# A change to a kernel

A Trainium2 kernel in raw Bass. Each change is traced through the code before it is run; then its result is given, and at the end why.

## The inputs

From the reference program:

~~~python
kernel_name = 'mk_conv_attn_hybrid_d2_conv_nchw512_r4_2ff3ba'
~~~

The reference program's inputs, by name, type and shape:

~~~text
x: float32 [16, 128, 32, 32]
L0_conv_width: float32 []
L0_conv_damp: float32 []
L1_attn_W_q: float32 [128, 128]
L1_attn_W_k: float32 [128, 128]
L1_attn_W_v: float32 [128, 128]
L1_attn_W_out: float32 [128, 128]
L1_ffn_gfc1_w: float32 [128, 128]
L1_ffn_gfc1_b: float32 [128]
L1_ffn_gfc2_w: float32 [8, 128]
L1_ffn_gfc2_b: float32 [8]
L1_ffn_W1: float32 [512, 128]
L1_ffn_b1: float32 [512]
L1_ffn_W2: float32 [128, 512]
L1_ffn_b2: float32 [128]
L1_ffn_ln_g: float32 [128]
L1_ffn_ln_b: float32 [128]
L1_ffn_tv_W1: float32 [8, 512, 128]
L1_ffn_tv_b1: float32 [8, 512]
L1_ffn_tv_W2: float32 [8, 128, 512]
L1_ffn_tv_b2: float32 [8, 128]
L1_ffn_tv_ln_g: float32 [8, 128]
L1_ffn_tv_ln_b: float32 [8, 128]
~~~

## The kernel

This version passes the check below. Parts that the changes do not touch are left out, as marked.

~~~python
from contextlib import ExitStack
import numpy as np
import concourse.bass as bass
from concourse import mybir
F32 = mybir.dt.float32
F16 = mybir.dt.float16
BF16 = mybir.dt.bfloat16
ALU = mybir.AluOpType
ACT = mybir.ActivationFunctionType
AX = mybir.AxisListType
B, C, T = 16, 128, 1024
P = 128
TILES = T // P
NT = B * TILES
HALF = 4
NHALF = NT // HALF
NH, DH = 8, 16
VW = DH + 1
NP = NH // 2
F, E = 512, 8
FC = F // P
# ... lines 22 to 25 left out
GB = 8
NG = B // GB
# ... lines 28 to 34 left out
TENSOR_ORDER = [("state", 3), ("scores", 4), ("turn_out", 6), ("conv", 0), ("values", 5), ("out_project", 6),
                ("project", 0), ("gate", 13)]
SCALAR_ORDER = [("normalise", 10), ("relu_qk", 2), ("split_x", 0), ("tv_hi", 0), ("read_t1", 7), ("gate_relu", 14),
# ... lines 38 to 43 left out
SYNC_ORDER = [("turn_z", 10), ("turn", 2), ("load_x", 3), ("load_tv", 3), ("store", 8)]
FFN_TENSOR_ORDER = [("up_0", 0), ("up_3", 0), ("up_1", 0), ("down_0", 1), ("down_1", 1), ("down_2", 1),
                    ("down_3", 1), ("up_2", 0), ("turn", 3)]
FFN_SCALAR_ORDER = [("hidden_3", 0), ("hidden_1", 0), ("hidden_hi_0", 0), ("hidden_0", 0), ("normalise", 2),
                    ("hidden_2", 0), ("hidden_hi_2", 0), ("finish", 3)]
FFN_VECTOR_ORDER = [("copy_b1", 0), ("stats", 2), ("hidden_lo_0", 1), ("hidden_lo_2", 1), ("add_up", 3),
                    ("mean_var", 2), ("add_eps", 2), ("hidden_hi_1", 0), ("copy_w2", 0), ("shift", 2),
                    ("hidden_hi_3", 0), ("hidden_lo_1", 0), ("hidden_lo_3", 0)]
FFN_GPSIMD_ORDER = [("rsqrt", 2), ("gain", 2)]
# ... lines 53 to 56 left out
_COLS = [("cas", P), ("ident", P), ("maskneg", P), ("blk", 2 * VW), ("delta", FI), ("delta2", FI),
         ("onehot", B), ("pos", 1), ("fmask", 1), ("nodc", 1), ("lncoef", P), ("mhalf", HALF)]
# ... lines 59 to 64 left out
def shape_constants():
# ... lines 66 to 84 left out
    merge = 0.03
    co = np.zeros((P, P), np.float32)
    co[:E] = merge
    co[E] = 1 - E * merge
    put("lncoef", co)
    put("mhalf", np.full((P, HALF), -0.5))
    return k
def build(nc, d):
    top = ExitStack()
    with top:
        def sb(ctx, name, shape, dt=F32):
            return ctx.enter_context(nc.sbuf_tensor(name, shape, dt))
        def sem(name):
            return top.enter_context(nc.semaphore(name))
# ... lines 99 to 103 left out
        onehoth = sb(top, "onehot_f16", [P, B], F16)
        delta2h = sb(top, "delta2_f16", [P, GB, FI], F16)
# ... lines 106 to 153 left out
        with ExitStack() as su:
            xf = sb(early, "x_f32", [P, 2, HALF * P])
# ... lines 156 to 172 left out
            pa = su.enter_context(nc.psum_tensor("setup_psum", [P, 8, 512], F32))
            SQ = ["L1_attn_W_q", "L1_attn_W_k", "L1_attn_W_v", "L1_attn_W_out", "L1_ffn_gfc1_w"]
            with nc.Block() as block:
                @block.sync
                def _(sp):
# ... lines 178 to 182 left out
                    for hf in range(2):
                        sp.dma_start(xf[:, hf, :], d["x"][0:P, hf * HALF * P:(hf + 1) * HALF * P])\
# ... lines 185 to 201 left out
                def _(dve):
# ... lines 203 to 226 left out
                    nc.vector.tensor_copy(onehoth[:, :], kcol("onehot"))
                    nc.vector.tensor_copy(delta2h[:, :, :],
                                          kcol("delta2").unsqueeze(1).broadcast_to([P, GB, FI]))
# ... lines 230 to 266 left out
                def _(act):
# ... lines 268 to 270 left out
                    nc.scalar.activation(w2s[:, :].rearrange("p (a c) -> p a c", c=P),
                                         kc[:, COL["cas"][0]:COL["cas"][1]].unsqueeze(1).broadcast_to([P, DO * F // P, P]),
# ... lines 273 to 280 left out
                    nc.scalar.activation(gf2rep[:, :, :], gf2T[:, :].unsqueeze(2).broadcast_to([P, E, FI]), ACT.Copy)
                @block.tensor
                def _(pe):
# ... lines 284 to 287 left out
                    for i in range(5):
                        last = nc.tensor.transpose(pa[:, 2 + i // 4, (i % 4) * 128:(i % 4) * 128 + 128], wsq[:, i, :],
                                                   ident)
                    last.then_inc(s_wtr, 1)
# ... lines 292 to 303 left out
        with early, ExitStack() as pa_:
            xh = sb(pa_, "x_hi", [P, 2, HALF * P], F16)
            xl = sb(pa_, "x_lo", [P, 2, HALF * P], F16)
# ... lines 307 to 323 left out
            p_a = pa_.enter_context(nc.psum_tensor("p_a", [P, NH * P], F32))
            p_o = pa_.enter_context(nc.psum_tensor("p_o", [P, 512], F32))
# ... lines 326 to 342 left out
            def at_least(eng, s, value):
                if not isinstance(value, int) or value > 0:
                    eng.wait_ge(s, value)
            def batch(stages, b):
                for slot in range(TILES):
                    for k, stage_ in stages:
                        d, t = divmod(slot - k, TILES)
                        if isinstance(b, int) and not 0 <= b + d < B:
                            continue
                        stage_(b + d, t)
            def run(eng, order, stages):
                stages = [(skew, stages[name]) for name, skew in order]
                for b in range(2):
                    batch(stages, b)
                with eng.Fori(2, B) as b:
                    batch(stages, b)
                for b in range(B, B + 2):
                    batch(stages, b)
            def cap(n):
                return min(n, NT) if isinstance(n, int) else n
            with nc.Block() as block:
                @block.sync
                def _(sp):
                    def load_x(b, t):
                        if t % HALF or isinstance(b, int) and b + 1 == B:
                            return
                        hf = t // HALF
                        sp.wait_ge(ones_set, 1)
                        sp.wait_ge(xl_ready, TILES // 2 * b + 2 * (hf + 1))
                        sp.dma_start(xf[:, hf, :], d["x"][bass.ds((b + 1) * P, P), hf * HALF * P:(hf + 1) * HALF * P])\
                            .then_inc(x_loaded[hf], 16)
                    def turn(b, t):
                        n = TILES * b + t
                        parts, used = (n + 1, n - 3) if isinstance(n, int) else (sp.to_reg(n + 1), sp.to_reg(n - 3))
# ... lines 377 to 382 left out
                    def turn_z(b, t):
                        n = TILES * b + t
                        parts = n + 1 if isinstance(n, int) else sp.to_reg(n + 1)
                        sp.wait_ge(ones_set, 1)
                        sp.wait_ge(zlo_ready, parts)
                        sp.dma_start_transpose(zz[:, :, bass.ds(n * P, P)],
                                               zp[:, t % 4, :, :].rearrange("p w c -> p (w c)"))\
                            .then_inc(z_turned[t % 4], 16)
                    def load_tv(b, t):
                        if t != 1 or isinstance(b, int) and b + 1 == B:
# ... lines 393 to 396 left out
                    def tv_rows(b):
                        for i, src in enumerate((d["L1_ffn_tv_W1"].rearrange("e (i o) d -> (e i) (o d)", i=FI),
                                                 d["L1_ffn_tv_W2"].rearrange("e (i o) f -> (e i) (o f)", i=FI))):
                            sp.dma_start(tvs[:, i, :], src[:, bass.ds(b * TVW, TVW)]).then_inc(tv_loaded, 16)
                    def store(b, t):
                        if t % 2 == 0:
                            return
                        pair = t // 2
                        hf, i = pair // 2, pair % 2
                        sp.wait_ge(ones_set, 1)
                        sp.wait_ge(t1_ready, TILES * b + 2 * (pair + 1))
                        sp.dma_start(d["t1"][bass.ds((2 * b + hf) * P, P), 2 * C * i:2 * C * (i + 1)],
                                     yt[:, 2 * pair:2 * pair + 2, :].rearrange("p a c -> p (a c)"))\
                            .then_inc(t1_stored[pair], 16)
                    tv_rows(0)
                    stages = {"load_x": load_x, "load_tv": load_tv, "store": store, "turn": turn, "turn_z": turn_z}
                    stages = [(skew, stages[name]) for name, skew in SYNC_ORDER]
                    batch(stages, 0)
                    for part, (done, src) in enumerate(((s_bhi, bwh), (s_blo, bwl))):
                        sp.wait_ge(done, 1)
                        sp.dma_start(d["base_parts"][part].rearrange("i p w -> p i w"), src[:, :, :])\
# ... lines 418 to 420 left out
                    for i, rows in enumerate((w1s, w2s)):
                        for part in range(2):
                            sp.dma_start(rows[part * FI:(part + 1) * FI, :],
                                         d["base_parts"][part, i].rearrange("(a r) w -> a (r w)", a=FI))\
                                .then_inc(base_placed, 16)
                    batch(stages, 1)
                    with sp.Fori(2, B - 1) as b:
                        batch(stages, b)
                    for b in range(B - 1, B + 2):
                        batch(stages, b)
# ... lines 431 to 433 left out
                def _(pe):
# ... lines 435 to 437 left out
                    def bank_read(stage, n):
                        uses = [u for u in banks if stage in u][0]
                        order = [name for name, _ in TENSOR_ORDER if name in uses]
                        previous = order[order.index(stage) - 1]
                        assert 2 * TILES - dict(TENSOR_ORDER)[stage] - before(stage, previous) + 1 > 0
                        if isinstance(n, int):
# ... lines 444 to 449 left out
                    def conv(b, t):
                        n = TILES * b + t
                        hf, j = t // HALF, t % HALF
# ... lines 453 to 460 left out
                    def project(b, t):
                        n = TILES * b + t
                        hf, j = t // HALF, t % HALF
# ... lines 464 to 472 left out
                    def state(b, t):
# ... lines 474 to 480 left out
                        if n == 0 if isinstance(n, int) else False:
# ... lines 482 to 487 left out
                        for h in range(NH):
                            e, kk = h % 2, pk[:, t % 4, 1, h, :]
                            o = sbank[64 * e:64 * e + 64, h // 2, e * VW:e * VW + DH]
                            last = mm(o, kk, vp[:, t, h, VW:VW + DH], start=False, stop=True, skip_group_check=True)
                        last.then_inc(su_done, 1)
                    def scores(b, t):
                        n = TILES * b + t
                        for eo in range(2):
                            at_least(pe, ahi_ready[eo], n)
                            at_least(pe, alo_ready[eo], n)
                            mm(p_a[:, eo * 512:(eo + 1) * 512], identb[:, :],
                               maskb[:, :].unsqueeze(1).broadcast_to([P, NP, P]),
                               start=True, stop=False, skip_group_check=True)
                        pe.wait_ge(qk_turned[t % 4], 32 * b + 16 * (t // 4 + 1))
                        for a in range(NP):
                            for eo in range(2):
                                r, c0 = 64 * eo, eo * 512 + a * P
                                last = mm(p_a[:, c0:c0 + P],
                                          qkT[r:r + 64, t % 4, 1, a, :], qkT[r:r + 64, t % 4, 0, a, :],
                                          start=False, stop=True, skip_group_check=True)
                                if a == NP - 1:
                                    last.then_inc(sc_done[eo], 1)
                    def values(b, t):
# ... lines 511 to 517 left out
                        for h in range(NH):
# ... lines 519 to 524 left out
                            last = mm(num[:, h, :], lo, vp[:, t, h, 0:VW], start=False, stop=True,
                                      skip_group_check=True)
                        if t:
                            for a in range(NP):
                                for part in range(2):
                                    last = mm(p_o[:, 2 * VW * a:2 * VW * (a + 1)], qkT[:, t % 4, 0, a, :],
                                              sp2[:, (t - 1) % 4, part, a, :], start=False, stop=True,
                                              skip_group_check=True)
                        last.then_inc(av_done, 1)
# ... lines 534 to 538 left out
                    def out_project(b, t):
                        n = TILES * b + t
                        hf, j = t // HALF, t % HALF
# ... lines 542 to 548 left out
                    def gate(b, t):
# ... lines 550 to 553 left out
                        hi, lo = zh[:, bass.ds(n * P, P)], zl[:, bass.ds(n * P, P)]
# ... lines 555 to 559 left out
                    run(pe, TENSOR_ORDER, {"conv": conv, "project": project, "state": state,
# ... lines 561 to 564 left out
                def _(act):
                    def split_x(b, t):
# ... lines 567 to 569 left out
                        hf, j = t // HALF, t % HALF
# ... lines 571 to 575 left out
                    def tv_hi(b, t):
# ... lines 577 to 580 left out
                        nc.scalar.activation(tv[0][:, :, bass.ds(b * TVW, TVW)], tvs[:, :, :], ACT.Copy, scale=WS)\
# ... lines 582 to 614 left out
                    def scores_hi(eo):
                        def stage_(b, t):
                            n = TILES * b + t
                            at_least(act, av_done, n - 1)
                            act.wait_ge(sc_done[eo], n + 1)
                            cols = slice(eo * 512, (eo + 1) * 512)
                            nc.scalar.activation(ah[:, t % 2, cols], p_a[:, cols], ACT.Relu).then_inc(ahi_ready[eo], 1)
                        return stage_
# ... lines 623 to 629 left out
                    def normalise(b, t):
# ... lines 631 to 635 left out
                    def gate_relu(b, t):
                        n = TILES * b + t
                        if isinstance(n, int) and n == 0:
# ... lines 639 to 641 left out
                        nc.scalar.activation(gjunk[:, :], p_m2[:, P:2 * P], ACT.Relu, bias=gf1b[:, 0:1], scale=1.0 / WS,
                                             accum_out=ghs[:, bass.ds(n, 1)]).then_inc(gate_ready, 1)
                    run(act, SCALAR_ORDER, {"tv_hi": tv_hi, "split_x": split_x, "read_t1": read_t1, "v_hi": v_hi,
                        "exp_qk": exp_qk, "relu_qk": relu_qk,
                        "scores_hi_0": scores_hi(0), "scores_hi_1": scores_hi(1),
                        "copy_out": copy_out, "normalise": normalise, "state_hi": state_hi, "gate_relu": gate_relu})
                @block.vector
                def _(dve):
# ... lines 650 to 653 left out
                    def mean_var1(b, t):
                        n = TILES * b + t
                        upto = n + 1 if isinstance(n, int) else dve.to_reg(n + 1)
# ... lines 657 to 659 left out
                    def tv_lo(b, t):
# ... lines 661 to 663 left out
                        cols = bass.ds(b * TVW, TVW)
# ... lines 665 to 704 left out
                    def scores_lo(eo):
                        def stage_(b, t):
                            n = TILES * b + t
                            at_least(dve, av_done, n - 1)
                            dve.wait_ge(ahi_ready[eo], n + 1)
                            cols = slice(eo * 512, (eo + 1) * 512)
                            nc.vector.scalar_tensor_tensor(al[:, t % 2, cols], p_a[:, cols], 0.0, ah[:, t % 2, cols],
                                                           ALU.max, ALU.subtract).then_inc(alo_ready[eo], 1)
                        return stage_
# ... lines 714 to 722 left out
                    def divide(b, t):
# ... lines 724 to 726 left out
                        nc.vector.tensor_tensor(o_[:, t % 2, :].rearrange("p (h i) -> p h i", i=DH), num[:, :, 0:DH],
                                                dn[:, t % 2, 1, :].unsqueeze(2).broadcast_to([P, NH, DH]), ALU.mult)\
# ... lines 729 to 733 left out
                    def mean_var2(b, t):
                        n = TILES * b + t
                        upto = n + 1 if isinstance(n, int) else dve.to_reg(n + 1)
# ... lines 737 to 740 left out
                    run(dve, VECTOR_ORDER, {"tv_lo": tv_lo, "stats1": stats1, "mean_var1": mean_var1, "v_lo": v_lo,
# ... lines 742 to 746 left out
                def _(pool):
# ... lines 748 to 758 left out
                    def qk_hi(w, done):
                        def stage_(b, t):
                            n = TILES * b + t
                            made, used = (n + 1, n - 3) if isinstance(n, int) else (pool.to_reg(n + 1),
                                                                                    pool.to_reg(n - 3))
                            pool.wait_ge(ones_set, 1)
                            pool.wait_ge(qk_ready, made)
                            for i in range(2):
                                at_least(pool, sc_done[i], used)
                            src = qk[:, t % 4, w * C:(w + 1) * C].rearrange("p (h i) -> p h i", i=DH)
                            dst = pk[:, t % 4, w, :, :].rearrange("p h (a b i) -> p h a b i", a=2, b=2)
                            dst = dst[:, :, :, 0, :] if w == 0 else dst[:, :, 0, :, :]
                            nc.gpsimd.tensor_copy(dst, src.unsqueeze(2).broadcast_to([P, NH, 2, DH])).then_inc(done, 1)
                        return stage_
                    def qk_lo(b, t):
# ... lines 774 to 776 left out
                        for w in range(2):
                            src = qk[:, t % 4, w * C:(w + 1) * C].rearrange("p (h i) -> p h i", i=DH)
                            lo = pk[:, t % 4, w, :, (1 + w) * DH:(2 + w) * DH]
                            last = nc.gpsimd.tensor_tensor(lo, src, pk[:, t % 4, w, :, 0:DH], ALU.subtract)
                        last.then_inc(lo_ready, 1)
                    def z_hi(b, t):
                        n = TILES * b + t
                        made, used = n + 1, 32 * b + 16 * (t // 4)
                        if not isinstance(n, int):
                            made, used = pool.to_reg(made), pool.to_reg(used)
                        pool.wait_ge(ones_set, 1)
                        pool.wait_ge(z_ready, made)
                        at_least(pool, z_turned[t % 4], used)
                        nc.gpsimd.tensor_copy(zp[:, t % 4, 0, :], z_[:, t % 2, :]).then_inc(zhi_ready, 1)
                    def z_lo(b, t):
                        n = TILES * b + t
                        pool.wait_ge(zhi_ready, n + 1)
                        nc.gpsimd.tensor_tensor(zp[:, t % 4, 1, :], z_[:, t % 2, :], zp[:, t % 4, 0, :], ALU.subtract)\
                            .then_inc(zlo_ready, 1)
                    def split_x(b, t):
                        if t % 2:
                            return
                        hf, j = t // HALF, t % HALF
                        cols = slice(j * P, (j + 2) * P)
                        pool.wait_ge(xh_ready, TILES // 2 * b + t // 2 + 1)
                        nc.gpsimd.tensor_tensor(xl[:, hf, cols], xf[:, hf, cols], xh[:, hf, cols], ALU.subtract)\
                            .then_inc(xl_ready, 1)
                    run(pool, GPSIMD_ORDER, {"rsqrt1": rsqrt1, "qk_lo": qk_lo,
                        "split_x": split_x,
                        "rsqrt2": rsqrt2, "q_hi": qk_hi(0, qhi_ready), "k_hi": qk_hi(1, khi_ready), "z_hi": z_hi, "z_lo": z_lo})
        with ExitStack() as pb:
            grep = sb(pb, "gate_by_row", [P, B])
            g9 = sb(pb, "gate_and_one", [E + 1, B])
            gsum = sb(pb, "gate_hidden_batch_sums", [P, B])
            gbf = sb(pb, "gate_blocks_f32", [P, B, FI])
            gbh = sb(pb, "gate_blocks_hi", [P, B, FI], F16)
            gbl = sb(pb, "gate_blocks_lo", [P, B, FI], F16)
            b1m = sb(pb, "merged_b1", [P, FC, B])
            b1s = sb(pb, "merged_b1_of_batch", [P, 2, FC])
            b2s = sb(pb, "merged_b2_rows", [P, C], F16)
            b2f = sb(pb, "merged_b2_f32", [B, C])
            wm1 = [sb(pb, f"merged_W1_{s}", [P, GB * F], F16) for s in ("hi", "lo")]
            wm2 = [sb(pb, f"merged_W2_{s}", [P, FC, GB * C], F16) for s in ("hi", "lo")]
            w2b = sb(pb, "merged_W2_of_batch", [P, 2, 2, FC, C], F16)
            ohb = sb(pb, "onehot_of_batch", [P, 2, P], F16)
            hf_ = sb(pb, "h_f32", [P, FC, 512])
            hh = sb(pb, "h_hi", [P, 2, FC, 512], F16)
            hl = sb(pb, "h_lo", [P, 2, FC, 512], F16)
            t1b = sb(pb, "t1_back", [P, 2, HALF, C])
            rn = sb(pb, "normed", [P, 2, HALF, C])
            rs = sb(pb, "ffn_stats", [P, 2, HALF, 6])
            rmv = sb(pb, "ffn_mean_var", [P, 2, HALF, 2])
            rr = sb(pb, "ffn_rstd_shift", [P, 2, 3, HALF])
            ob = sb(pb, "out_tile", [P, 2, 512])
            ps = pb.enter_context(nc.psum_tensor("psb", [P, 8, 512], F32))
            (b1_ready, gs_ready, g_done, g9r, b12_done, b_chain, gb_ready, mg_done, mhi_ready, mlo_ready,
             w2_copied, f2_done, fbn, fmv, fve, frs, fsh, n_ready, gain_ready, v_ready,
             t_done, ob_ready) = [sem(s) for s in (
                "b1_ready gs_ready g_done g9_ready b12_done b_chain gb_ready mg_done mhi_ready mlo_ready "
                "w2_copied f2_done fbn fmv fve frs fsh n_ready gain_ready v_ready "
                "t_done ob_ready").split()]
            up_done, h_ready, hhi_ready, hlo_ready = [[sem(f"{s}_{c}") for c in range(FC)] for s in
                                                      ("up_done", "h_ready", "hhi_ready", "hlo_ready")]
            b2_cleared = sem("b2_rows_cleared")
            t1_loaded = [sem(f"t1_loaded_{i}") for i in range(2)]
            out_stored = [sem(f"out_stored_{i}") for i in range(2)]
            NB_ = 16
            NQ = 2 * GB
            def at_least(eng, s, value):
# ... lines 846 to 868 stand in the diff
                    dst = wm1[part][:, :].rearrange("p (m o) -> p m o", o=FO)[:, :, 4 * i:4 * i + 4]
                else:
                    dst = wm2[part][:, i // 2, :].rearrange("p (m o) -> p m o", o=DO)
                    dst = dst[:, :, 4 * (i % 2):4 * (i % 2) + 4]
                return src, dst
# ... lines 874 to 901 stand in the diff
                def _(pe):
                    mm = nc.tensor.matmul
                    pe.wait_ge(gs_ready, 1)
                    mm(ps[:, 4, 0:B], gf2rep[:, :, :].rearrange("p e i -> p (e i)"), gsum[:, :], start=True, stop=True)
                    mm(ps[0:E, 5, 0:B], gf2T[:, :], gsum[:, :], start=True, stop=True).then_inc(g_done, 1)
                    def merge_biases():
                        pe.wait_ge(g9r, 1)
                        for c in range(FC):
                            mm(ps[:, 6, c * B:(c + 1) * B], t9b1[:, c * P:(c + 1) * P], g9[:, :], start=(c == 0),
                               stop=True, skip_group_check=True)
                        mm(ps[0:B, 7, 0:C], g9[:, :], t9b2[:, :], start=True, stop=True).then_inc(b12_done, 1)
                    def merge(g, banks_):
                        for k in banks_:
                            kind, i = k // 8, k % 8
                            if k >= 4:
                                pe.wait_ge(mlo_ready, NB_ * g + k - 3)
                            elif g:
                                pe.wait_ge(h_ready[k], NQ * g)
                                pe.wait_ge(hhi_ready[k], NQ * g)
                            for j in range(4):
                                if kind == 0:
                                    c0 = (4 * i + j) * C
                                    th, tl, base = tv[0][:, 0, :], tv[1][:, 0, :], w1s
                                else:
                                    c0 = (4 * (i % 2) + j) * F + (i // 2) * P
                                    th, tl, base = tv[0][:, 1, :], tv[1][:, 1, :], w2s
                                o = ps[:, k % 4, j * P:(j + 1) * P]
                                gh, gl = (x[:, g * GB:(g + 1) * GB, :].rearrange("p b i -> p (b i)")
                                          for x in (gbh, gbl))
                                mm(o, th[:, c0:c0 + P], gh, start=True, stop=False)
                                mm(o, th[:, c0:c0 + P], gl, start=False, stop=False)
                                mm(o, tl[:, c0:c0 + P], gh, start=False, stop=False)
                                last = mm(o, base[:, c0:c0 + P], delta2h[:, :, :].rearrange("p b i -> p (b i)"),
                                          start=False, stop=True)
# ... lines 936 to 942 stand in the diff
                            z = [x[:, bass.ds(q * HALF * P, HALF * P)] for x in (zh, zl)]
                            mm(ps[:, c, :], w[0], z[0], start=True, stop=False)
                            mm(ps[:, c, :], w[0], z[1], start=False, stop=False)
                            mm(ps[:, c, :], w[1], z[0], start=False, stop=True).then_inc(up_done[c], 1)
# ... lines 947 to 958 stand in the diff
                            mm(o, ohb[:, bb, :], b2s[:, :], start=False, stop=False)
                            for c in range(FC):
                                if j == 0:
                                    pe.wait_ge(hlo_ready[c], q + 1)
                                hi, lo = hh[:, hf, c, cols], hl[:, hf, c, cols]
                                mm(o, hi, w2b[:, bb, 0, c, :], start=False, stop=False)
                                mm(o, hi, w2b[:, bb, 1, c, :], start=False, stop=False)
                                last = mm(o, lo, w2b[:, bb, 0, c, :], start=False, stop=(c == FC - 1))
                            if j == HALF - 1:
# ... lines 968 to 974 stand in the diff
                            last = nc.tensor.transpose(ps[:, 6 + hf, j * P:(j + 1) * P], rn[:, hf, j, :], ident)
                        last.then_inc(t_done, 1)
                    pe.wait_ge(base_placed, 16 * 4)
                    pe.wait_ge(gb_ready, 1)
# ... lines 979 to 989 stand in the diff
                        for k in banks_:
                            kind, i = k // 8, k % 8
                            act.wait_ge(mg_done, NB_ * g + k + 1)
                            if g and k == 0:
                                for c in range(FC):
                                    act.wait_ge(up_done[c], NQ * g)
                                act.wait_ge(w2_copied, GB * g)
                            src, dst = merged_views(kind, i, 0)
# ... lines 998 to 1006 stand in the diff
                                                 scale=1.0 / WS).then_inc(h_ready[c], 1)
# ... lines 1008 to 1023 stand in the diff
                            last = nc.scalar.activation(rn[:, hf, j, :], ps[:, 4 + hf, j * P:(j + 1) * P], ACT.Identity,
# ... lines 1025 to 1041 stand in the diff
                    def link(ins):
                        n[0] += 1
                        ins.then_inc(b_chain, 1)
                        dve.wait_ge(b_chain, n[0])
                    nc.vector.tensor_reduce(gsum[:, :], ghs[:, :].rearrange("p (b t) -> p b t", t=TILES), AX.X, ALU.add)\
                        .then_inc(gs_ready, 1)
                    link(nc.vector.memset(g9[:, :], 1.0))
                    dve.wait_ge(g_done, 1)
                    link(nc.vector.tensor_scalar(grep[:, :], ps[:, 4, 0:B], 1.0 / T, gf2brep[:, 0:1], ALU.mult, ALU.add))
                    nc.vector.tensor_scalar(g9[0:E, :], ps[0:E, 5, 0:B], 1.0 / T, gf2b[:, 0:1], ALU.mult, ALU.add)\
                        .then_inc(g9r, 1)
                    link(nc.vector.tensor_tensor(gbf[:, :, :], kcol("delta").unsqueeze(1).broadcast_to([P, B, FI]),
                                                 grep[:, :].unsqueeze(2).broadcast_to([P, B, FI]), ALU.mult))
                    link(nc.vector.tensor_copy(gbh[:, :, :], gbf[:, :, :]))
                    nc.vector.tensor_tensor(gbl[:, :, :], gbf[:, :, :], gbh[:, :, :], ALU.subtract).then_inc(gb_ready, 1)
                    def merged_biases():
                        dve.wait_ge(b12_done, 1)
                        dve.wait_ge(b2_cleared, 1)
                        nc.vector.tensor_copy(b1m[:, :, :], ps[:, 6, 0:FC * B].rearrange("p (c b) -> p c b", c=FC))
                        link(nc.vector.tensor_scalar(b2f[:, :], ps[0:B, 7, 0:C], WS, None, ALU.mult))
                        link(nc.vector.tensor_copy(b2s[0:B, :], b2f[:, :]))
                        link(nc.vector.tensor_tensor(b2s[32:32 + B, :], b2f[:, :], b2s[0:B, :], ALU.subtract))
                    def merged_lo(g, banks_):
                        for k in banks_:
                            kind, i = k // 8, k % 8
                            dve.wait_ge(mhi_ready, NB_ * g + k + 1)
                            src, hi = merged_views(kind, i, 0)
                            _, lo = merged_views(kind, i, 1)
                            nc.vector.tensor_tensor(lo, src, hi, ALU.subtract).then_inc(mlo_ready, 1)
# ... lines 1071 to 1161 stand in the diff
        "L1_ffn_tv_ln_g", "L1_ffn_tv_ln_b"]
def kernel(**inputs):
    import concourse.bacc as bacc
    from concourse.bass_utils import run_bass_kernel_spmd
    nc = bacc.Bacc("TRN2", target_bir_lowering=False, num_devices=1)
    arrays, aps = {}, {}
    for name in _INS:
        a = np.ascontiguousarray(inputs[name])
        if name == "x":
            a = a.reshape(B * C, T)
        if a.ndim == 0:
            a = a.reshape(1)
        arrays["in_" + name] = a
    arrays["in_consts"] = shape_constants()
    for name, a in arrays.items():
        aps[name[3:]] = nc.dram_tensor(name, a.shape, mybir.dt.from_np(a.dtype), kind="ExternalInput").ap()
    aps["t1"] = nc.dram_tensor("t1_rows", (NHALF * P, HALF * C), F32, kind="Internal").ap()
    aps["base_parts"] = nc.dram_tensor("base_parts", (2, 2, P, BW), F16, kind="Internal").ap()
    aps["out"] = nc.dram_tensor("out_0", (B * C, T), F32, kind="ExternalOutput").ap()
    build(nc, aps)
    r = run_bass_kernel_spmd(nc, [arrays], core_ids=[0])
    return r.results[0]["out_0"].reshape(B, C, 32, 32)
~~~

## The check

Each version is built for the chip and then run in the instruction-level simulator with its race detector on. The run must end, and the outputs must be finite and agree with the reference within bounds. A version can fail by a data race, a semaphore race, a deadlock, NaN or inf, wrong values, a read of memory that it has not written, or a refusal by the build. The simulator fills memory that was never written with NaN and refuses most reads of bytes that still belong to an earlier tile. The race detector takes semaphore waits and drains, with what follows from them, as order. Queue order serves between TensorE's matmuls and transposes, except in the row-tile case below; on another engine it does not order a compute instruction's write after an earlier compute instruction's read, whatever the distance. It also counts as data races, when nothing orders them, two engines on one PSUM bank and 32-partition quadrant, reads included; two matmuls from different row tiles of one tiling mode into one bank and quadrant; and two Pool instructions in which different Q7 cores both read or both write the same 16 partitions, the cores being counted from each operand's start partition. A wait on an engine's compute instruction covers its earlier compute instructions. Most reads of SBUF or PSUM bytes last written under another tensor's name are refused, padding included.

## Change 1, to the kernel above

~~~diff
--- before.py
+++ after.py
@@ -846,23 +846,23 @@
                 if not isinstance(value, int) or value > 0:
                     eng.wait_ge(s, value)
             HB = 4
-            MERGE_PARTS = [range(0, 7), range(7, 12), range(12, NB_)]
-            def run(eng, g, order, stages, merge_next=None):
+            def run(eng, order, stages, merge_next=None):
                 stages = [(skew, stages[name]) for name, skew in order]
                 for slot in range(HB):
                     for k, stage_ in stages:
                         if slot >= k:
-                            stage_(g, 0, slot - k)
-                with eng.Fori(1, NQ // HB) as pair:
-                    for slot in range(HB):
-                        for k, stage_ in stages:
-                            stage_(g, pair + (slot - k) // HB, (slot - k) % HB)
-                for slot in range(NQ, NQ + HB - 1):
+                            stage_(0, 0, slot - k)
+                for g in range(NG):
+                    if g and merge_next:
+                        merge_next(g, range(NB_))
+                    with eng.Fori(NQ // HB * g + (0 if g else 1), NQ // HB * (g + 1)) as pair:
+                        for slot in range(HB):
+                            for k, stage_ in stages:
+                                stage_(g, pair + (slot - k) // HB, (slot - k) % HB)
+                for slot in range(NG * NQ, NG * NQ + HB - 1):
                     for k, stage_ in stages:
-                        if slot - k < NQ:
-                            stage_(g, (slot - k) // HB, (slot - k) % HB)
-                    if merge_next and g + 1 < NG:
-                        merge_next(g + 1, MERGE_PARTS[slot - NQ])
+                        if slot - k < NG * NQ:
+                            stage_(NG - 1, (slot - k) // HB, (slot - k) % HB)
             def merged_views(kind, i, part):
                 src = ps[:, i % 4, :].rearrange("p (j m) -> p m j", j=4)
                 if kind == 0:
@@ -874,28 +874,24 @@
             with nc.Block() as block:
                 @block.sync
                 def _(sp):
-                    def load(g, bl, hf):
-                        q = NQ * g + 2 * bl + hf
-                        if not (isinstance(bl, int) and bl == 0):
+                    def load(b, hf):
+                        q = 2 * b + hf
+                        if not (isinstance(b, int) and b == 0):
                             sp.wait_ge(v_ready, q - 1)
                         sp.dma_start(t1b[:, hf, :, :].rearrange("p a c -> p (a c)"), d["t1"][bass.ds(q * P, P), :])\
                             .then_inc(t1_loaded[hf], 16)
-                    def store(g, bl, hf):
-                        b = GB * g + bl
+                    def store(b, hf):
                         sp.wait_ge(ob_ready, 2 * b + hf + 1)
                         sp.dma_start(d["out"][bass.ds(b * P, P), hf * 512:(hf + 1) * 512], ob[:, hf, :])\
                             .then_inc(out_stored[hf], 16)
-                    for g in range(NG):
-                        if g:
-                            sp.wait_ge(v_ready, NQ * g)
-                        load(g, 0, 0)
-                        load(g, 0, 1)
-                        with sp.Fori(1, GB) as bl:
-                            for hf in range(2):
-                                load(g, bl, hf)
-                                store(g, bl - 1, hf)
-                        store(g, GB - 1, 0)
-                        store(g, GB - 1, 1)
+                    load(0, 0)
+                    load(0, 1)
+                    with sp.Fori(1, B) as b:
+                        for hf in range(2):
+                            load(b, hf)
+                            store(b - 1, hf)
+                    store(B - 1, 0)
+                    store(B - 1, 1)
                     sp.wait_ge(out_stored[0], 16 * (B + 1))
                     sp.wait_ge(out_stored[1], 16 * (B + 1))
                 @block.tensor
@@ -936,7 +932,7 @@
                             last.then_inc(mg_done, 1)
                     def up(c):
                         def stage_(g, pair, h):
-                            q, bl = NQ * g + HB * pair + h, 2 * pair + h // 2
+                            q, bl = HB * pair + h, 2 * pair + h // 2 - GB * g
                             at_least(pe, h_ready[c], q)
                             at_least(pe, hhi_ready[c], q)
                             w = [x[:, bass.ds(bl * F + c * P, P)] for x in wm1]
@@ -947,12 +943,12 @@
                         return stage_
                     def down(j):
                         def stage_(g, pair, h):
-                            q, hf, bb = NQ * g + HB * pair + h, h % 2, h // 2
+                            q, hf, bb = HB * pair + h, h % 2, h // 2
                             o = ps[:, 4 + hf, j * P:(j + 1) * P]
                             cols = slice(j * P, (j + 1) * P)
                             if j == 0:
                                 if hf == 0:
-                                    pe.wait_ge(w2_copied, GB * g + 2 * pair + bb + 1)
+                                    pe.wait_ge(w2_copied, 2 * pair + bb + 1)
                                 at_least(pe, n_ready, q - 1)
                             mm(o, zh[:, bass.ds(q * HALF * P + j * P, P)], ident_ws[:, :], start=True, stop=False)
                             mm(o, zl[:, bass.ds(q * HALF * P + j * P, P)], ident_ws[:, :], start=False, stop=False)
@@ -968,7 +964,7 @@
                                 last.then_inc(f2_done, 1)
                         return stage_
                     def turn(g, pair, h):
-                        q, hf = NQ * g + HB * pair + h, h % 2
+                        q, hf = HB * pair + h, h % 2
                         pe.wait_ge(v_ready, q + 1)
                         at_least(pe, ob_ready, q)
                         for j in range(HALF):
@@ -979,11 +975,10 @@
                     merge(0, range(4))
                     merge_biases()
                     merge(0, range(4, NB_))
-                    for g in range(NG):
-                        pe.wait_ge(mlo_ready, NB_ * (g + 1))
-                        run(pe, g, FFN_TENSOR_ORDER, {
-                            **{f"up_{c}": up(c) for c in range(FC)}, **{f"down_{j}": down(j) for j in range(HALF)},
-                            "turn": turn}, merge)
+                    pe.wait_ge(mlo_ready, NB_)
+                    run(pe, FFN_TENSOR_ORDER, {
+                        **{f"up_{c}": up(c) for c in range(FC)}, **{f"down_{j}": down(j) for j in range(HALF)},
+                        "turn": turn}, merge)
                 @block.scalar
                 def _(act):
                     def merged_hi(g, banks_):
@@ -998,9 +993,9 @@
                             nc.scalar.activation(dst, src, ACT.Copy).then_inc(mhi_ready, 1)
                     def hidden(c):
                         def stage_(g, pair, h):
-                            q = NQ * g + HB * pair + h
+                            q = HB * pair + h
                             if h % 2 == 0:
-                                act.wait_ge(b1_ready, GB * g + 2 * pair + h // 2 + 1)
+                                act.wait_ge(b1_ready, 2 * pair + h // 2 + 1)
                             at_least(act, hlo_ready[c], q)
                             act.wait_ge(up_done[c], q + 1)
                             nc.scalar.activation(hf_[:, c, :], ps[:, c, :], ACT.Relu, bias=b1s[:, h // 2, c:c + 1],
@@ -1008,16 +1003,16 @@
                         return stage_
                     def hidden_hi(c):
                         def stage_(g, pair, h):
-                            q = NQ * g + HB * pair + h
+                            q = HB * pair + h
                             if h % 2 == 0:
-                                act.wait_ge(b1_ready, GB * g + 2 * pair + h // 2 + 1)
+                                act.wait_ge(b1_ready, 2 * pair + h // 2 + 1)
                             at_least(act, f2_done, q - 1)
                             act.wait_ge(up_done[c], q + 1)
                             nc.scalar.activation(hh[:, h % 2, c, :], ps[:, c, :], ACT.Relu,
                                                  bias=b1s[:, h // 2, c:c + 1], scale=1.0 / WS).then_inc(hhi_ready[c], 1)
                         return stage_
                     def normalise(g, pair, h):
-                        q, hf = NQ * g + HB * pair + h, h % 2
+                        q, hf = HB * pair + h, h % 2
                         act.wait_ge(fsh, q + 1)
                         at_least(act, t_done, q - 1)
                         for j in range(HALF):
@@ -1025,17 +1020,16 @@
                                                         bias=rr[:, hf, 1, j:j + 1], scale=rr[:, hf, 0, j:j + 1])
                         last.then_inc(n_ready, 1)
                     def finish(g, pair, h):
-                        q, hf = NQ * g + HB * pair + h, h % 2
+                        q, hf = HB * pair + h, h % 2
                         act.wait_ge(t_done, q + 1)
-                        act.wait_ge(out_stored[hf], 16 * (GB * g + 2 * pair + h // 2 + 1))
+                        act.wait_ge(out_stored[hf], 16 * (2 * pair + h // 2 + 1))
                         nc.scalar.activation(ob[:, hf, :], ps[:, 6 + hf, :], ACT.Identity, bias=lnb[:, 0:1])\
                             .then_inc(ob_ready, 1)
                     merged_hi(0, range(NB_))
-                    for g in range(NG):
-                        run(act, g, FFN_SCALAR_ORDER, {
-                            **{f"hidden_{c}": hidden(c) for c in range(FC)},
-                            **{f"hidden_hi_{c}": hidden_hi(c) for c in range(FC)},
-                            "normalise": normalise, "finish": finish}, merged_hi)
+                    run(act, FFN_SCALAR_ORDER, {
+                        **{f"hidden_{c}": hidden(c) for c in range(FC)},
+                        **{f"hidden_hi_{c}": hidden_hi(c) for c in range(FC)},
+                        "normalise": normalise, "finish": finish}, merged_hi)
                 @block.vector
                 def _(dve):
                     n = [0]
@@ -1071,91 +1065,89 @@
                     def copy_b1(g, pair, h):
                         if h % 2:
                             return
-                        q, bb = NQ * g + HB * pair + h, h // 2
+                        q, bb = HB * pair + h, h // 2
                         at_least(dve, f2_done, q - 2)
-                        nc.vector.tensor_copy(b1s[:, bb, :], b1m[:, :, bass.ds(GB * g + 2 * pair + bb, 1)].squeeze(2))\
+                        nc.vector.tensor_copy(b1s[:, bb, :], b1m[:, :, bass.ds(2 * pair + bb, 1)].squeeze(2))\
                             .then_inc(b1_ready, 1)
                     def copy_w2(g, pair, h):
                         if h % 2:
                             return
-                        q, bb, bl = NQ * g + HB * pair + h, h // 2, 2 * pair + h // 2
+                        q, bb, b = HB * pair + h, h // 2, 2 * pair + h // 2
                         at_least(dve, f2_done, q - 2)
                         nc.vector.tensor_copy(ohb[:, bb, :],
-                                              onehoth[:, bass.ds(GB * g + bl, 1)].broadcast_to([P, P]))
+                                              onehoth[:, bass.ds(b, 1)].broadcast_to([P, P]))
                         for part in range(2):
-                            last = nc.vector.tensor_copy(w2b[:, bb, part, :, :], wm2[part][:, :, bass.ds(bl * C, C)])
+                            last = nc.vector.tensor_copy(w2b[:, bb, part, :, :], wm2[part][:, :, bass.ds((b - GB * g) * C, C)])
                         last.then_inc(w2_copied, 1)
                     def hidden_hi(c):
                         def stage_(g, pair, h):
-                            q = NQ * g + HB * pair + h
+                            q = HB * pair + h
                             at_least(dve, f2_done, q - 1)
                             dve.wait_ge(h_ready[c], q + 1)
                             nc.vector.tensor_copy(hh[:, h % 2, c, :], hf_[:, c, :]).then_inc(hhi_ready[c], 1)
                         return stage_
                     def hidden_lo(c):
                         def stage_(g, pair, h):
-                            q = NQ * g + HB * pair + h
+                            q = HB * pair + h
                             dve.wait_ge(h_ready[c], q + 1)
                             dve.wait_ge(hhi_ready[c], q + 1)
                             nc.vector.tensor_tensor(hl[:, h % 2, c, :], hf_[:, c, :], hh[:, h % 2, c, :], ALU.subtract)\
                                 .then_inc(hlo_ready[c], 1)
                         return stage_
                     def stats(g, pair, h):
-                        q, hf = NQ * g + HB * pair + h, h % 2
+                        q, hf = HB * pair + h, h % 2
                         dve.wait_ge(f2_done, q + 1)
                         for j in range(HALF):
                             last = nc.vector.bn_stats(rs[:, hf, j, :], ps[:, 4 + hf, j * P:(j + 1) * P])
                         last.then_inc(fbn, 1)
                     def mean_var(g, pair, h):
-                        q, hf = NQ * g + HB * pair + h, h % 2
+                        q, hf = HB * pair + h, h % 2
                         dve.wait_ge(gs_ready, 1)
                         dve.wait_ge(fbn, q + 1)
                         for j in range(HALF):
                             last = nc.vector.bn_aggr(rmv[:, hf, j, :], rs[:, hf, j, :])
                         last.then_inc(fmv, 1)
                     def add_eps(g, pair, h):
-                        q, hf = NQ * g + HB * pair + h, h % 2
+                        q, hf = HB * pair + h, h % 2
                         dve.wait_ge(fmv, q + 1)
                         nc.vector.tensor_scalar(rr[:, hf, 2, :], rmv[:, hf, :, 1], EPS * WS * WS, None, ALU.add)\
                             .then_inc(fve, 1)
                     def shift(g, pair, h):
-                        q, hf = NQ * g + HB * pair + h, h % 2
+                        q, hf = HB * pair + h, h % 2
                         dve.wait_ge(frs, q + 1)
                         nc.vector.scalar_tensor_tensor(rr[:, hf, 1, :], rmv[:, hf, :, 0], -1.0, rr[:, hf, 0, :],
                                                        ALU.mult, ALU.mult).then_inc(fsh, 1)
                     def add_up(g, pair, h):
-                        q, hf = NQ * g + HB * pair + h, h % 2
+                        q, hf = HB * pair + h, h % 2
                         dve.wait_ge(gain_ready, q + 1)
-                        dve.wait_ge(t1_loaded[hf], 16 * (GB * g + 2 * pair + h // 2 + 1))
+                        dve.wait_ge(t1_loaded[hf], 16 * (2 * pair + h // 2 + 1))
                         nc.vector.tensor_tensor(rn[:, hf, :, :], rn[:, hf, :, :], t1b[:, hf, :, :], ALU.add)\
                             .then_inc(v_ready, 1)
                     merged_lo(0, range(4))
                     merged_biases()
                     merged_lo(0, range(4, NB_))
-                    for g in range(NG):
-                        dve.wait_ge(mlo_ready, NB_ * (g + 1))
-                        run(dve, g, FFN_VECTOR_ORDER, {
-                            "copy_b1": copy_b1, "copy_w2": copy_w2, "stats": stats, "mean_var": mean_var,
-                            "add_eps": add_eps, "shift": shift, "add_up": add_up,
-                            **{f"hidden_hi_{c}": hidden_hi(c) for c in range(FC)},
-                            **{f"hidden_lo_{c}": hidden_lo(c) for c in range(FC)}}, merged_lo)
+                    dve.wait_ge(mlo_ready, NB_)
+                    run(dve, FFN_VECTOR_ORDER, {
+                        "copy_b1": copy_b1, "copy_w2": copy_w2, "stats": stats, "mean_var": mean_var,
+                        "add_eps": add_eps, "shift": shift, "add_up": add_up,
+                        **{f"hidden_hi_{c}": hidden_hi(c) for c in range(FC)},
+                        **{f"hidden_lo_{c}": hidden_lo(c) for c in range(FC)}}, merged_lo)
                 @block.gpsimd
                 def _(pool):
                     nc.gpsimd.memset(b2s[:, :], 0.0).then_inc(b2_cleared, 1)
                     def gain(g, pair, h):
-                        q, hf = NQ * g + HB * pair + h, h % 2
+                        q, hf = HB * pair + h, h % 2
                         pool.wait_ge(n_ready, q + 1)
                         nc.gpsimd.tensor_tensor(rn[:, hf, :, :], rn[:, hf, :, :],
                                                 lng[:, :].unsqueeze(1).broadcast_to([P, HALF, C]), ALU.mult)\
                             .then_inc(gain_ready, 1)
                     def rsqrt(g, pair, h):
-                        q, hf = NQ * g + HB * pair + h, h % 2
+                        q, hf = HB * pair + h, h % 2
                         pool.wait_ge(fve, q + 1)
                         nc.gpsimd.tensor_tensor(rr[:, hf, 0, :], rr[:, hf, 2, :], kcol("mhalf"), ALU.pow).then_inc(frs, 1)
                     nc.gpsimd.memset(ob[:, 0, :], 0.0).then_inc(out_stored[0], 16)
                     nc.gpsimd.memset(ob[:, 1, :], 0.0).then_inc(out_stored[1], 16)
-                    for g in range(NG):
-                        run(pool, g, FFN_GPSIMD_ORDER, {"rsqrt": rsqrt, "gain": gain})
+                    run(pool, FFN_GPSIMD_ORDER, {"rsqrt": rsqrt, "gain": gain})
 _INS = ["x", "L0_conv_width", "L0_conv_damp", "L1_attn_W_q", "L1_attn_W_k", "L1_attn_W_v", "L1_attn_W_out",
         "L1_ffn_gfc1_w", "L1_ffn_gfc1_b", "L1_ffn_gfc2_w", "L1_ffn_gfc2_b", "L1_ffn_W1", "L1_ffn_b1", "L1_ffn_W2",
         "L1_ffn_b2", "L1_ffn_ln_g", "L1_ffn_ln_b", "L1_ffn_tv_W1", "L1_ffn_tv_b1", "L1_ffn_tv_W2", "L1_ffn_tv_b2",
~~~

### Trace

Step 1. The hunks in order.
- `run` loses its `g` argument. It becomes one pipeline over all 32 half-batches, with `merge_next(g, range(NB_))` between the `Fori` loops, and `MERGE_PARTS` goes.
- SP: `load`/`store` are indexed by batch b, one `Fori(1, B)`; touches t1b, ob, v_ready, ob_ready, out_stored.
- PE: `up` uses `bl = 2 * pair + h // 2 - GB * g`; `down` and `turn` use a global q. The per-group `pe.wait_ge(mlo_ready, NB_ * (g + 1))` becomes a single `pe.wait_ge(mlo_ready, NB_)`.
- ACT: the same reindexing in hidden, hidden_hi, normalise, finish.
- DVE: the same; `copy_w2` slices wm2 at `(b - GB * g) * C`; the per-group mlo_ready wait becomes one.
- Pool: reindexing only.

Step 2. Loop bounds. B=16, GB=8, NG=2, NQ=16, HB=4. The prologue runs slots 0 to 3. Group 0 runs `Fori(1, 4)`, slots 4 to 15. Group 1 runs `Fori(4, 8)`, slots 16 to 31. The tail runs slots 32 to 34 with `slot - k < 32`. A stage of skew 3 in slot 34 gets q=31, and pair `31 // 4 = 7`, h=3. Every q in 0..31 occurs once per stage.

Step 3. Does a skewed stage get the wrong g? In pair=4, slot 0, a skew-1 stage gets pair 3, h=3 (q=15) with g=1. The stages that index by g are `up_*` (skew 0) and `copy_w2` (skew 0). For pair 4, h=0, bl is 8+0-8=0, and `copy_w2` takes b=8, offset 0. The last is pair 7, h=3: bl=15+... 2*7+1-8=7. The indices close; `down`, `stats` and the rest do not use g.

Step 4. SP. `load(b, hf)` waits `v_ready >= 2b+hf-1`, so add_up of q-2, the earlier user of t1b[hf], is done. `store(b-1, hf)` waits `ob_ready >= 2(b-1)+hf+1`. At b=1, load(1,0) waits v_ready 1 and store(0,0) waits ob_ready 1. The end waits 16*17: one memset plus 16 stores per half. This balances.

Step 5. Can the merge in mid-pipeline deadlock? When PE reaches `merge(1, range(16))` it has issued ups to q=15, downs to 14, turns to 12. For k<4 it waits `h_ready[k] >= 16` and `hhi_ready[k] >= 16`. `hidden_0..3` and all four `hidden_hi` have skew 0, so q=15 lies in slot 15 on ACT and DVE, ahead of their own merges. Slot 15 needs: normalise(13) on fsh 14, then shift(13), rsqrt(13), add_eps(13), and stats(13) on f2_done 14, which down(13) in PE slot 14 gives. finish(12) needs turn(12) in PE slot 15, which needs add_up(12) in DVE slot 15, which needs gain(12) in Pool slot 14. None of this needs slot 16. After that, PE bank k and ACT k and DVE k follow each other through mg_done, mhi_ready, mlo_ready. No cycle.

Step 6. Overwrite of the merged weights. `merged_hi(1, ...)` at k=0 waits `up_done[c] >= 16` for all c and `w2_copied >= 8`. Both counts cover group 0: up q=15 and copy_w2 of b=7 (slot 14). DVE's lo writes follow `mhi_ready >= 17`, so wm1[1] and wm2[1] are covered through ACT. Closed by those two waits.

Step 7. DVE reads its own merged_lo output: `copy_w2` for b=8 reads `wm2[1]` after `merged_lo(1)`, and the wait `mlo_ready >= 32` is no longer there. In slot 16 the FFN_VECTOR_ORDER puts stats(14), mean_var(14) and add_eps(14) before copy_w2. `dve.wait_ge(fmv, q + 1)` = 15 in add_eps is met by mean_var(14), which DVE issued after the merge. A wait on an engine's compute instruction covers its earlier compute instructions, so the writes are ordered. wm2[0] is covered by `mhi_ready` up to 32 inside merged_lo.

Step 8. PE after its merge. The old loop had `pe.wait_ge(mlo_ready, 32)` before group 1's first `up`. What takes its place? Inside `merge`, for k=15: `pe.wait_ge(mlo_ready, NB_ * g + k - 3)` = 16+15-3 = 28. That covers DVE's lo reads for k up to 11. After k=15 the printed `last.then_inc(mg_done, 1)` ends the function, and `run` enters `Fori(4, 8)` at once.

Step 9. Are group 1's first matmuls safe with mlo_ready at 28? The wm1 data they read comes from k=0..7 (`kind == 0`), so 28 suffices for that. Their output is another matter: `mm(ps[:, c, :], w[0], z[0], start=True, stop=False)` writes bank c. Banks 0 to 3 then hold merge results k=12 to 15 (`ps[:, k % 4, ...]`), which `merged_hi` on ACT and `merged_lo` on DVE read through `src = ps[:, i % 4, :]`.

Step 10. Which waits does `up` offer? `at_least(pe, h_ready[c], q)` and `at_least(pe, hhi_ready[c], q)` with q=16: both already reached 16 before merge(1) for k<4, and the merge does not raise them. So they pass at once. PE order in slot 16 is up_0, up_3, up_1, then down. No other wait stands between the last merge matmul and up_3.

Step 11. Timing by hand. PE finishes k=15 in bank 3 and raises mg_done to 32; ACT may only then start `act.wait_ge(mg_done, 32)` for bank 3, after k=14. Meanwhile PE does three 512-column matmuls of up_0 on bank 0, then up_3 on bank 3. ACT's read of bank 3 and DVE's lo subtraction of the same bank have no order against up_3's write. Likewise up_0 on bank 0 against DVE's lo for k=12, needing mlo_ready 29. The Trainium skill's PSUM page says the hardware does not arbitrate two engines on one bank and quadrant: it raises an error, and reads return wrong data. Values would suffer too, as W2's last merged blocks would be read after hidden pre-activations replace them.

Step 12. Remaining places. Banks 4 to 7 are not touched by the group-1 merge. Pool has no merge and simply waits on fve and n_ready. b1s/b1m use 2*pair+bb, 0..15. Nothing further is found.

Step 13. Weighing. The build and the first group should go through, with no deadlock. The fault met first is at the start of group 1: PE's `up_0`, `up_3` and `up_1` write banks 0, 3 and 1 while the reads of the merge results there (k=12, 15 and 13) by ACT and DVE are unordered against them, since PE has waited only for mlo_ready 28 where 32 is needed. It holds on every schedule, because no wait supplies the order. Wrong values would follow from the same fault. The forecast is a data race on PSUM.

Verdict before the run: it fails with a data race (chance of passing: 4 in 100).

### Result

The version failed with a data race.

~~~text
PsumBankConflict: PSUM bank conflict (core 0): PE WRITE(psb) and the earlier DVE READ(psb) both use PSUM bank 0, partitions 0-31, and nothing orders them: the earlier instruction is DVE instruction #2273 and engine PE is only synchronized with DVE instructions through #2272.
Prior Instruction I-9165 : DVE TensorTensor wait:S[mhi_ready]>=29 out=[dt.float16@merged_W2_lo_set+2048:[[4096, 128], [8, 128], [1, 4]]] in=[dt.float32@psb_set:[[4096, 128], [1, 128], [128, 4]], dt.float16@merged_W2_hi_set+2048:[[4096, 128], [8, 128], [1, 4]]] op=AluOpType.subtract  update:S[mlo_ready]++1
Current Instruction I-7476 :  PE Matmult out=[dt.float32@psb_set:[[4096, 128], [1, 512]]] in=[dt.float16@zT_hi_lo_set:R[PE_tmp_7464][[32768, 128], [1, 512]], dt.float16@merged_W1_hi_set:R[PE_tmp_7474][[4096, 128], [1, 128]]] start_tensor_calc=True stop_tensor_calc=False tile_size=(128, 128) tile_position=(0, 0) 
~~~

## Trying a fix

Step 11 found this fault: `up_0`, the PE matmul into bank 0, races DVE #2273, the subtraction waiting for `mhi_ready` 29, hence k=12. PE is synchronized only through #2272, matching Step 8's 28. PE needs `mlo_ready` at 32, which also covers banks 1 to 3.

~~~diff
--- before.py
+++ after.py
@@ -931,4 +931,6 @@
                                           start=False, stop=True)
                             last.then_inc(mg_done, 1)
+                        if g:
+                            pe.wait_ge(mlo_ready, NB_ * (g + 1))
                     def up(c):
                         def stage_(g, pair, h):
~~~

After merge(1), PE waits for `mlo_ready` 32. DVE's last subtraction follows `mhi_ready` 32, so both engines' reads of banks 0 to 3 are ordered before `up`. DVE reaches 32 without any group-1 matmul, so no cycle appears. `copy_w2` stays ordered by the `fbn` and `fmv` waits issued after DVE's merge. The risk left is a second fault in group 1 or the joined tail, which the first run never reached. Chance of passing: 90 in 100.

The patched version passed the check.

The run confirms that a PE wait for 32 closes the conflict and that the joined tail holds; the patched version was not run on a chip. It cures the fault, giving up the overlap of `up_0` with the last three subtractions. The forecast's "without any group-1 matmul" is false: DVE needs the matmuls of `merge(1, ...)`, but none of group 1's `up` matmuls.

## Why change 1 failed

A TensorE write to a PSUM bank must be ordered against every other engine's access to the same bank and quadrant, here after the reads of the merge results, whatever data its own inputs need. The check counts an unordered pair on one bank and quadrant as a race. Before the change, the wait at the head of each group's loop gave this order, for ACT's reads too, since each lo subtraction follows its `mhi_ready`.

On a chip the Trainium skill's PSUM page says such overlap is not arbitrated: it raises PSUM_COLLISION and reads go wrong. Even without overlap, `up_0` could replace the merged data before DVE reads it. Chip run: not run.

The trace in hindsight. The forecast of the trace was right. Steps 8 to 10 decided it, and the message confirms the second pair that step 11 named.

Step 11 holds for bank 3 as well. The message reports bank 0 because `up_0` comes before `up_3` in PE's order.

Step 13 holds: the missing order is there on every schedule, while a collision in time depends on the engines' speed.

The patched version keeps the merge placement, leaves DVE without the dropped `mlo_ready` wait, and passes.

To carry over. When per-group loops are fused into one pipeline and a per-group wait is dropped, recount the last wait left before the next writer of each PSUM bank, and check that it covers the final readers of that bank, not only the data the new stage consumes.
